# A change to a kernel

A Trainium2 kernel in Tile. Each change is traced through the code before it is run; then its result is given, and at the end why.

## The inputs

The reference program's inputs, by name, type and shape:

~~~text
x: float32 [2708, 512]
adj: float32 [2708, 2708]
L1_gnn_Wks: float32 [8, 512, 64]
L1_gnn_Wqs: float32 [8, 512, 64]
L1_gnn_Wvs: float32 [8, 512, 64]
L1_gnn_Wo: float32 [8, 64, 512]
L2_gnn_W1: float32 [512, 512]
L2_gnn_b1: float32 [512]
L2_gnn_W3: float32 [512, 512]
L2_gnn_b3: float32 [512]
L2_gnn_Wf: float32 [512, 512]
L2_gnn_bf: float32 [512]
L3_gnn_W: float32 [512, 512]
L3_gnn_b: float32 [512]
~~~

## The kernel

This version passes the check below. Parts that the changes do not touch are left out, as marked.

~~~python
from contextlib import ExitStack
from functools import partial
import concourse.bass as bass
import concourse.tile as tile
from concourse import mybir
from concourse.masks import make_identity
from concourse._compat import with_exitstack
FP = mybir.dt.float32
FR = mybir.dt.float32r
BF = mybir.dt.bfloat16
HF = mybir.dt.float16
U32 = mybir.dt.uint32
U8 = mybir.dt.uint8
I32 = mybir.dt.int32
AF = mybir.ActivationFunctionType
ALU = mybir.AluOpType
AX = mybir.AxisListType
PSUM = bass.MemoryType.PSUM
DRAM = bass.MemoryType.DRAM
P = 128
LN_EPS = 1e-5
NORM_EPS = 1e-12
MASK_SCALE = 1e16
SCORE_MAX = 1e8
SHIFT = 4096.0
UP = 1.0 + 2.0**-13
EPS12 = 2.0**-12
DENSE = 6
LEAD = 3
CHUNKS = (0, 10, 9, 8, 7, 7, 7, 7, 6, 6, 6, 6, 6, 6, 6, 5, 6, 5, 5, 5, 5, 2)
# ... lines 31 to 50 left out
):
    nc = tc.nc
    N, D = x.shape
    H, _, DK = wk_d.shape
    NT = (N + P - 1) // P
    NFULL = N // P
    TAIL = N - NFULL * P
    NCD = D // P
    BLK = 512
    NB = (N + BLK - 1) // BLK
    UNIT = 4
    assert N % UNIT == 0
    NCH = 8 * ((max(CHUNKS) + 7) // 8)
    NCA = max(CHUNKS)
    NCL = max(CHUNKS[LEAD:])
    def rows(t):
        return min(P, N - t * P)
    def dense_of(m):
        return 0 if m == NT - 1 else DENSE
    const = ctx.enter_context(tc.tile_pool(name="const", bufs=1))
    dram = ctx.enter_context(tc.tile_pool(name="dram", bufs=1, space=DRAM))
    ident = const.tile([P, P], FP, name="ident")
    make_identity(nc, ident)
    ones = const.tile([P, P], FP, name="ones")
    nc.gpsimd.memset(ones, 1.0)
    eps = const.tile([P, 1], FP, name="eps")
    nc.gpsimd.memset(eps, LN_EPS)
    x1 = [dram.tile([P, D], FP, name=f"x1_{t}") for t in range(NT)]
    x2 = [dram.tile([P, D], FP, name=f"x2_{t}") for t in range(NT)]
    hid = dram.tile([N + 1, D], FP, name="hid")
    hidr = dram.tile([N + 1 - DENSE * P, D], FP, name="hidr")
    y = dram.tile([N, D], FP, name="y")
    h0d = dram.tile([N + 1, D], FP, name="h0d")
    g1d = dram.tile([N + 1, D], FP, name="g1d")
    g2d = dram.tile([N + 1, D], FP, name="g2d")
    listed = [dram.tile([P, max(CHUNKS[m], 1), rows(m)], FP, name=f"lst_{m}") for m in range(NT)]
    nonzero = [
        dram.tile([P, dense_of(m) + CHUNKS[m], rows(m)], U8, name=f"nz_{m}") for m in range(NT)
    ]
    GROUP, QUAD = 3, P // 4
    NGROUP = (NT + GROUP - 1) // GROUP
    BEHIND = DENSE * P
    WIDE, LOW = (N - BEHIND) // 4, BEHIND // 2
    assert WIDE * 4 == N - BEHIND and WIDE < BLK and LOW * 2 == BEHIND
    cnt_b = dram.tile([NGROUP + 1, P, WIDE], BF, name="cnt_b")
    cnt_l = dram.tile([NGROUP + 1, P, LOW], BF, name="cnt_l")
    rank_b = dram.tile([NGROUP, P, WIDE], HF, name="rank_b")
    rank_l = dram.tile([1, N], HF, name="rank_l")
    idx = const.tile([P, NT], U32, name="idx")
    BAD_BOUND, BAD_NEG, BAD_MANY = NT, NT + 1, 2 * NT + 1
    bad = const.tile([P, 3 * NT + 1], FP, name="bad")
    nc.gpsimd.memset(bad, 0.0)
    flag = const.tile([P, 1], I32, name="flag")
    idx_g = const.tile([P, NT, NCH], U32, name="idx_g")
    rdeg = const.tile([P, NT], FP, name="rdeg")
    ones_b = const.tile([P, 1], BF, name="ones_b")
    nc.gpsimd.memset(ones_b, 1.0)
    adj_units = bass.AP(adj_t.tensor, 0, [[UNIT, N * N // UNIT], [1, UNIT]])
    def span(t):
        return slice(t * P, t * P + rows(t))
    def project(acc, hT, n, w):
        for c in range(NCD):
            nc.tensor.matmul(
                acc[:n], hT[:, c, :n], w[:, c, :], start=(c == 0), stop=(c == NCD - 1)
            )
    def load_w(pool, src, name, first=None):
        w = pool.tile([P, NCD, D], FP, name=name)
        if first:
            first(w)
        nc.sync.dma_start(out=w, in_=src.rearrange("(c p) k -> p c k", p=P))
        return w
    def norm(pool, xt, n, dst, func=AF.Identity):
        stats = pool.tile([P, nc.vector.BN_STATS_DIM], FP, name="stats")
        nc.vector.bn_stats(stats[:n], xt[:n])
        mv = pool.tile([P, nc.vector.BN_AGGR_DIM], FP, name="mv")
        nc.vector.bn_aggr(mv[:n], stats[:n])
        rstd = pool.tile([P, 1], FP, name="rstd")
        nc.scalar.activation(rstd[:n], mv[:n, 1:2], AF.Sqrt, bias=eps[:n])
        nc.vector.reciprocal(rstd[:n], rstd[:n])
        shift = pool.tile([P, 1], FP, name="shift")
        nc.vector.tensor_scalar(
            shift[:n], mv[:n, 0:1], rstd[:n], -1.0, op0=ALU.mult, op1=ALU.mult
        )
        nc.scalar.activation(dst[:n], xt[:n], func, scale=rstd[:n], bias=shift[:n])
    def transpose_relu(psum, hn, n, dst):
        pt = psum.tile([P, NCD, P], FP, name="pt")
        for c in range(NCD):
            nc.tensor.transpose(pt[:, c, :n], hn[:n, c * P : (c + 1) * P], ident[:n, :n])
        nc.scalar.activation(dst, pt[:, :, :n], AF.Relu)
    def split_b(hi, lo, s, v, scale=1.0):
        nc.scalar.activation(hi, v, AF.Copy, scale=UP * scale)
        if scale == 1.0:
            nc.vector.tensor_tensor(lo, v, hi.bitcast(FP), ALU.subtract)
        else:
            nc.vector.scalar_tensor_tensor(
                lo, v, scale, hi.bitcast(FP), op0=ALU.mult, op1=ALU.subtract
            )
        nc.vector.scalar_tensor_tensor(
            s, lo.bitcast(FP), SHIFT, hi.bitcast(FP), op0=ALU.mult, op1=ALU.add
        )
        nc.scalar.activation(lo, lo.bitcast(FP), AF.Copy, scale=-SHIFT)
    def split_w(pool, raw, tag):
        w = [pool.tile([P, NCD, D], FR, name=f"{tag}{i}") for i in range(3)]
        for c in range(NCD):
            split_b(*(part[:, c, :] for part in w), raw[:, c, :])
        return w
    short = ctx.enter_context(ExitStack())
    wset = short.enter_context(tc.tile_pool(name="wset", bufs=1))
    with tc.tile_pool(name="l0_slab", bufs=2) as slabs, tc.tile_pool(
        name="l0_h", bufs=1
    ) as hp, tc.tile_pool(name="l0_w", bufs=2) as wp, tc.tile_pool(
        name="l0_acc", bufs=2, space=PSUM
    ) as ps_acc, tc.tile_pool(name="l0_small", bufs=1, space=PSUM) as ps_small, tc.tile_pool(
        name="l0_list", bufs=3, space=PSUM
    ) as ps_list, tc.tile_pool(name="l0_tr", bufs=1, space=PSUM) as ps_tr, tc.tile_pool(
        name="l0_y", bufs=1, space=PSUM
    ) as ps_y:
        zero = wp.tile([1, D], FP, name="xt", bufs=3)
# ... lines 169 to 172 left out
        idx_a = hp.tile([P, NT, NCH], U32, name="idx_a")
        counts = hp.tile([P, GROUP, QUAD], BF, name="counts")
# ... lines 175 to 177 left out
        ahead_of = hp.tile([P, P], FP, name="ahead_of")
# ... lines 179 to 181 left out
        place_i = hp.tile([P, NCH], I32, name="place_i")
        nc.gpsimd.iota(place_i, pattern=[[P, NCH]], base=1, channel_multiplier=1)
        places = hp.tile([P, NCH], FP, name="places")
        nc.vector.tensor_copy(places, place_i)
        pending, pending_c = [], []
        def in_slab():
            return slabs.tile([P, N], FP, name="ar", bufs=3).bitcast(HF)
        def count(masks):
            ms = list(masks)
            r, g = len(ms), NGROUP if ms[0] == 0 else ms[0] // GROUP
            for num, w, first, dst in ((2, LOW, 0, cnt_l), (4, WIDE, BEHIND, cnt_b)):
                bank = ps_list.tile([P, BLK], FP, name="list")
# ... lines 194 to 205 left out
                t = hp.tile([P, w], BF, name=f"counts{num}")
# ... lines 207 to 211 left out
        def degrees():
# ... lines 213 to 215 left out
            deg = ps_list.tile([P, NT], FP, name="list")
# ... lines 217 to 226 left out
            if TAIL:
                nc.vector.reciprocal(rdeg[:TAIL, NFULL:], deg[:TAIL, NFULL:])
        def load_counts(g, r, dst):
            for num, w, first, src in ((2, LOW, 0, cnt_l), (4, WIDE, BEHIND, cnt_b)):
                nc.sync.dma_start(
                    out=dst[:, first : first + num * w].rearrange("i (b w) -> i b w", b=num),
                    in_=src[g, : num * QUAD].rearrange("(b i) w -> i b w", b=num)[:r],
                )
        def rank_blocks(ms, last_block):
            rk = hp.tile([P, WIDE], HF, name="rk")
            sums, offs = (wp.tile([P, 1], FP, name=name) for name in ("sums", "offs"))
            nc.vector.tensor_scalar(
                rk, last_block, 1.0, None, op0=ALU.min, op1=ALU.add, accum_out=sums
            )
            ahead = ps_list.tile([P, BLK], FP, name="list")
            nc.tensor.matmul(ahead[:, :1], ahead_of, sums, start=True, stop=True)
            nc.scalar.copy(offs, ahead[:, :1])
            nc.vector.tensor_tensor_scan(rk, rk, rk, offs[:, 0:1], ALU.add, ALU.max)
            nc.sync.dma_start(out=rank_b[ms[0] // GROUP], in_=rk)
# ... lines 246 to 265 left out
        def load_ranks(m):
            first = dense_of(m) * P
            num = N - first
            if first:
                ranks = slabs.tile([P, N + 1 - BEHIND], HF, name="ranks", bufs=2)
# ... lines 271 to 275 left out
                )
            else:
                ranks = in_slab()[:, : N + 1]
                nc.sync.dma_start(out=ranks[:, :N], in_=rank_l.to_broadcast([P, N]))
            ranks_of[m] = ranks
        def search(m):
# ... lines 282 to 284 left out
            end = wp.tile([P, 1], FP, name="end")
            nc.vector.tensor_scalar_add(end, ranks[:, num - 1 : num], 1.0)
            nc.vector.tensor_copy(ranks[:, num : num + 1], end)
            want = wp.tile([P, NCH], FP, name="want")
            nc.vector.tensor_scalar(want, places, end, None, op0=ALU.min)
            for c0 in range(0, CHUNKS[m], 8):
                c = slice(c0, c0 + 8)
                at = wp.tile([P, 8], U32, name="found")
# ... lines 293 to 301 left out
                node = wp.tile([P, 8], FP, name="node")
# ... lines 303 to 320 left out
        NGG = NT - DENSE
        h0 = {}
        def load_h0(ts):
            for t in ts:
                h0[t] = hp.tile([P, D], FP, name=f"h{t}")
                nc.sync.dma_start(out=h0[t][: rows(t)], in_=x[span(t)])
        def norm_h0(ts):
            for t in ts:
                n = rows(t)
                norm(wp, h0[t], n, h0[t], AF.Relu)
                nc.gpsimd.dma_start(out=h0d[span(t)], in_=h0[t][:n])
        def behind(dst, last):
            nc.vector.tensor_copy(dst, last)
        wv = wset.tile([P, NCD, D], FP, name="wa0")
        wo = wset.tile([P, NCD, D], FP, name="wa1")
        def load_values():
            for h in range(H):
                nc.sync.dma_start(
                    out=wv[:, :, h * DK : (h + 1) * DK],
                    in_=wv_d[h].rearrange("(c p) k -> p c k", p=P),
                )
            nc.sync.dma_start(out=wo, in_=wo_d.rearrange("(c p) k -> p c k", p=P))
        def value_weights():
            wvo = hp.tile([P, NCD, D], FP, name="wvo")
            wvt = wset.tile([P, NCD, D], FP, name="wa2")
            for r in range(NCD):
                pt = ps_tr.tile([P, NCD, P], FP, name="pt")
# ... lines 348 to 350 left out
            for r in range(NCD):
                acc = ps_y.tile([P, D], FP, name="yacc")
# ... lines 353 to 355 left out
        def score_bound(last):
            sq = hp.tile([P, 2], FP, name="sq")
            for i, src in enumerate((wq_d, wk_d)):
                wqk = wset.tile([P, NCD, D], FP, name=f"wa{i}")
                wqk = wqk.rearrange("p c k -> p (c k)")
                behind(wqk[:1, :1], last)
                nc.sync.dma_start(
                    out=wqk, in_=src.rearrange("h (a b) k -> (h a) (b k)", a=P // H)
                )
                nc.scalar.activation(wqk, wqk, AF.Square, accum_out=sq[:, i : i + 1])
            tot = ps_small.tile([P, P], FP, name="rb")
# ... lines 367 to 373 left out
        FIRST = list(range(LEAD, LEAD + GROUP))
        ZERO = list(range(LEAD))
        LATE = FIRST + ZERO
        masks, row, slab = {}, {}, {}
        def load_slab(m):
            n = rows(m)
            if m in slab:
                return
            slab[m] = slabs.tile([P, N], FP, name="ar", bufs=3)
            nc.sync.dma_start(out=slab[m][:n], in_=adj[m * P : m * P + n])
        def flag_negative(m, sum_sgn, cnt):
            n = rows(m)
            nc.vector.tensor_tensor(
                bad[:n, BAD_NEG + m : BAD_NEG + m + 1], sum_sgn[:n], cnt[:n], ALU.not_equal
            )
        def count_signs(m):
            sgn = slabs.tile([P, N], BF, name="sgn", bufs=GROUP)
            cnt, sum_sgn = (wp.tile([P, 1], FP, name=name, bufs=4) for name in ("cnt", "sum_sgn"))
            nc.scalar.activation(sgn, slab[m], AF.Sign, accum_out=sum_sgn)
            nc.scalar.activation(sgn, sgn, AF.Relu, accum_out=cnt)
            flag_negative(m, sum_sgn, cnt)
        def row_norm(m):
            n = rows(m)
            ar = slab[m]
            cnt, sum_sgn = (wp.tile([P, 1], FP, name=name, bufs=4) for name in ("cnt", "sum_sgn"))
            rn, deg = (wp.tile([P, 1], FP, name=name, bufs=10) for name in ("rn", "deg"))
            sgn = slabs.tile([P, N], BF, name="sgn", bufs=GROUP)
            nc.scalar.activation(sgn[:n], ar[:n], AF.Sign, accum_out=sum_sgn[:n])
            if m in LATE:
                cnt = sum_sgn
            else:
                nc.scalar.activation(sgn[:n], sgn[:n], AF.Relu, accum_out=cnt[:n])
            nc.scalar.activation(rn[:n], cnt[:n], AF.Sqrt)
            nc.vector.tensor_scalar_max(rn[:n], rn[:n], NORM_EPS)
            nc.vector.reciprocal(rn[:n], rn[:n])
            if m not in LATE:
                flag_negative(m, sum_sgn, cnt)
            masks[m], row[m] = sgn, (rn, deg, cnt)
        def row_sum(m):
            n = rows(m)
            ar = slab[m]
            rn, deg, cnt = row[m]
            rsum = wp.tile([P, 1], FP, name="rsum")
            nc.scalar.activation(ar[:n], ar[:n], AF.Copy, accum_out=rsum[:n])
            nc.vector.scalar_tensor_tensor(
                deg[:n], cnt[:n], rn[:n], rsum[:n], op0=ALU.mult, op1=ALU.add
            )
            nc.vector.reciprocal(deg[:n], deg[:n])
        def attended(m):
# ... lines 423 to 426 left out
            top = wp.tile([P, 8], FP, name="top")
            nc.vector.max(top[:n], ar[:n])
            at_top = wp.tile([P, 8], U32, name="at_top")
# ... lines 430 to 438 left out
        def gather_adj(m):
            n, num = rows(m), CHUNKS[m]
            for c0 in range(0, num, NCL):
                k = min(NCL, num - c0)
                ac = slabs.tile([P, NCL, P], FP, name="ac", bufs=3)
                for c in range(k):
                    nc.gpsimd.indirect_dma_start(
                        out=ac[:, c, :n],
                        out_offset=None,
                        in_=adj_units,
# ... lines 449 to 452 left out
                if m < LEAD:
                    nc.gpsimd.dma_start(out=listed[m][:, c0 : c0 + k], in_=ac[:, :k, :n])
            gathers[m] = ac[:, :k, :n]
        def gather_rows(m):
            gs = []
            for c in range(CHUNKS[m]):
                g = hp.tile([P, D], FP, name=f"h{DENSE + gather_slot[0] % NGG}")
# ... lines 460 to 478 left out
        def load_block(m, ts):
            n, k = rows(m), rows(ts[0])
            at = slabs.tile([P, PIECE0, P], FP, name="at", bufs=3)
            nc.sync.dma_start(
                out=at[:k, : len(ts), :n],
                in_=adj_t[
                    ts[0] * P : ts[0] * P + k * len(ts), m * P : m * P + n
                ].rearrange("(t p) m -> p t m", p=k),
            )
            return at, k
        def incidence(m):
            n = rows(m)
            rn = row[m][0]
            dg = wp.tile([P, P], FP, name="dg")
            nc.vector.tensor_scalar(dg[:n, :n], ident[:n, :n], rn[:n], None, op0=ALU.mult)
            rb = ps_small.tile([P, P], FP, name="rb")
            nc.tensor.matmul(rb[:, :n], ones[:n], dg[:n, :n], start=True, stop=True)
            def add_head(inc, a, k, num):
                nc.vector.scalar_tensor_tensor(
                    inc,
                    a,
                    0.0,
                    rb[:k, :n].unsqueeze(1).to_broadcast([k, num, n]),
                    op0=ALU.is_gt,
                    op1=ALU.mult,
                )
                nc.vector.tensor_tensor(inc, inc, a, ALU.add)
# ... lines 506 to 510 left out
            for ts in pieces:
                at, k = blocks.pop(m) if m in blocks else load_block(m, ts)
                d = (slice(0, k), slice(0, len(ts)), slice(0, n))
                inc = slabs.tile([P, PIECE0, P], FP, name="inc", bufs=3)
                add_head(inc[d], at[d], k, len(ts))
                pairs += [(inc[:k, i, :n], h0[t][:k]) for i, t in enumerate(ts)]
            if m >= LEAD:
                ac, gs = gathers.pop(m)
                pending.append(lambda: nc.sync.dma_start(out=listed[m], in_=ac))
                inc = slabs.tile([P, NCL, P], FP, name="incl")[:, : CHUNKS[m], :n]
# ... lines 521 to 531 left out
        def do_next(num=1):
            for job in todo[:num]:
                if job.func is search and job.args[0] not in ranks_of:
                    load_ranks(job.args[0])
                job()
                if job.func is search:
                    listable.add(job.args[0])
            del todo[:num]
            if todo and todo[0].func is search and todo[0].args[0] not in ranks_of:
                load_ranks(todo[0].args[0])
# ... lines 542 to 566 left out
        def gathers_to(m):
            while near[0] <= min(m + 1, NT - 1) and near[0] in listable:
                gather_adj(near[0])
                near[0] += 1
            while far[0] <= min(m, near[0] - 1):
                gather_rows(far[0])
                far[0] += 1
        def after(m, hn):
            n = rows(m)
            hT = wp.tile([P, NCD, P], FP, name="hT")
            transpose_relu(ps_tr, hn, n, hT[:, :, :n])
            yacc = ps_y.tile([P, D], FP, name="yacc")
            project(yacc, hT, n, wvo)
            yo = wp.tile([P, D], FP, name="yo")
            nc.scalar.copy(yo[:n], yacc[:n])
            pending.append(
                lambda: nc.sync.dma_start(out=y[m * P : m * P + n], in_=yo[:n])
            )
        def load_x(m):
            n = rows(m)
            xs[m] = wp.tile([P, D], FP, name="xt", bufs=3)
            nc.sync.dma_start(out=xs[m][:n], in_=x[m * P : m * P + n])
        def store(m, xt):
            n = rows(m)
            pending.append(lambda: nc.sync.dma_start(out=x1[m][:n], in_=xt[:n]))
        def flush_counts():
            for issue in pending_c:
                issue()
            pending_c.clear()
        def flush():
            flush_counts()
            for issue in pending:
                issue()
            pending.clear()
# ... lines 601 to 609 left out
        incs, hns, xs = {0: incidence(0)}, {}, {}
# ... lines 611 to 619 left out
        for m in range(NT):
# ... lines 621 to 628 left out
            acc = ps_acc.tile([P, D], FP, name="acc")
# ... lines 630 to 643 left out
            hns[m] = wp.tile([P, D], FP, name="hn")
# ... lines 645 to 673 left out
    gp = short.enter_context(tc.tile_pool(name="g", bufs=1))
    wsetb = short.enter_context(tc.tile_pool(name="wsetb", bufs=1))
    ap = short.enter_context(tc.tile_pool(name="ap", bufs=2))
    wp = short.enter_context(tc.tile_pool(name="wp", bufs=2))
    ps_a = short.enter_context(tc.tile_pool(name="ps_a", bufs=2, space=PSUM))
    ps_t = short.enter_context(tc.tile_pool(name="ps_t", bufs=2, space=PSUM))
    ps_p = short.enter_context(tc.tile_pool(name="ps_p", bufs=1, space=PSUM))
    NGG = 8
    NSLOT = NT - 2
# ... lines 683 to 686 left out
    x3_last = dram.tile([P, D], FP, name="x3_last")
    idx_h = gp.tile([P, NT, NCA], U32, name="idx_h")
    NMARK = DENSE + NCA
    gather_slot = [0]
    def gathered():
        name = f"gg{gather_slot[0] % NGG}"
        gather_slot[0] += 1
        return gp.tile([P, D], FP, name=name)
    def sum_banks(dst, main, mixed, n):
        nc.scalar.activation(dst[:n], main[:n], AF.Copy, scale=1.0 - EPS12)
        nc.vector.scalar_tensor_tensor(
            dst[:n], mixed[:n], EPS12, dst[:n], op0=ALU.mult, op1=ALU.add
        )
    def sum_banks_scaled(dst, main, mixed, n):
        nc.scalar.activation(dst[:n], main[:n], AF.Copy, scale=SHIFT - 1.0)
        nc.vector.tensor_tensor(dst[:n], mixed[:n], dst[:n], ALU.add)
    def relu_parts(v, n):
        pt = ps_t.tile([P, NCD, P], FP, name="pt")
        for c in range(NCD):
            nc.tensor.transpose(pt[:, c, :n], v[:n, c * P : (c + 1) * P], ident[:n, :n])
        hi, lo, s = (
            wp.tile([P, NCD, P], FR, name=f"v_{part}") for part in ("hi", "lo", "s")
# ... lines 709 to 718 left out
    def project3(parts, n, w, pool=None, names=("main", "mixed")):
        hi, lo, s = parts
        whi, wlo, ws = w
        main, mixed = ((pool or ps_p).tile([P, D], FP, name=name) for name in names)
        for acc, a, b, first, last in (
            (main, hi, whi, True, False),
            (main, lo, wlo, False, True),
            (mixed, s, ws, True, True),
        ):
            for c in range(NCD):
                nc.tensor.matmul(
                    acc[:n],
                    a[:, c, :n],
                    b[:, c, :],
                    start=first and c == 0,
                    stop=last and c == NCD - 1,
                )
        return main, mixed
    PIECE = 3
    dense = [list(range(t, min(t + PIECE, DENSE))) for t in range(0, DENSE, PIECE)]
    others = [list(range(t, min(t + PIECE, NFULL))) for t in range(DENSE, NFULL, PIECE)]
    if TAIL:
        others.append([NFULL])
    def load_piece(m, ts):
        n, k = rows(m), rows(ts[0])
        raw = ap.tile([P, PIECE, P], FP, name="raw", bufs=3)
        nc.sync.dma_start(
            out=raw[:k, : len(ts), :n],
            in_=adj_t[ts[0] * P : ts[0] * P + k * len(ts), m * P : m * P + n].rearrange(
                "(t p) m -> p t m", p=k
            ),
        )
        return raw[:k, : len(ts), :n], k
    def load_listed(m):
        ac = ap.tile([P, NCA, P], FP, name="ac")[:, : CHUNKS[m], : rows(m)]
        nc.sync.dma_start(out=ac, in_=listed[m])
        return ac
    def gather(m, gd, gs=None, index=idx_g):
        gs = gs or [gathered() for _ in range(CHUNKS[m])]
        for c in range(CHUNKS[m]):
            nc.gpsimd.indirect_dma_start(
                out=gs[c],
                out_offset=None,
                in_=gd[:, :],
                in_offset=bass.IndirectOffsetOnAxis(ap=index[:, m, c : c + 1], axis=0),
            )
        return gs
    def aggregate(m, parts, shifted, gd, marked):
        n = rows(m)
        whole, num = dense_of(m), CHUNKS[m]
        if marked:
            nz = ap.tile([P, NMARK, P], U8, name="nz", bufs=3)
            def mark(i, a):
                k, ts = a.shape[:2]
                nc.scalar.activation(nz[:k, i : i + ts, :n], a, AF.Sign)
        main = ps_a.tile([P, D], FP, name="agg") if dense_of(m) else None
        mixed = ps_a.tile([P, D], FP, name="aggs")
        chunks = []
        if num:
            ac = load_listed(m)
            chunks = [(ac[:, c, :], g) for c, g in enumerate(gather(m, gd))]
            if marked:
                mark(whole, ac)
        for ts in dense if dense_of(m) else []:
            gs = [parts(t) for t in ts]
            raw, k = load_piece(m, ts)
            hi, lo, s = (
                ap.tile([P, PIECE, P], FR, name=f"a_{part}") for part in ("hi", "lo", "s")
            )
            d = (slice(0, k), slice(0, len(ts)), slice(0, n))
            if marked:
                mark(ts[0], raw)
            nc.scalar.activation(hi[d], raw, AF.Copy, scale=UP)
            nc.vector.tensor_tensor(lo[d], raw, hi[d].bitcast(FP), ALU.subtract)
            nc.vector.scalar_tensor_tensor(
                s[d], lo[d].bitcast(FP), SHIFT, hi[d].bitcast(FP), op0=ALU.mult, op1=ALU.add
            )
            for i, t in enumerate(ts):
                ghi, glo, gs_ = gs[i]
                first, last = t == 0, t == DENSE - 1
                for acc, a, b, st, sp in (
                    (main, hi, ghi, first, False),
                    (main, lo, glo, False, last),
                    (mixed, s, gs_, first, False),
                ):
                    nc.tensor.matmul(acc[:n], a[:k, i, :n], b[:k], start=st, stop=sp)
        if chunks:
            for c, (a, g) in enumerate(chunks):
# ... lines 807 to 812 left out
                )
        else:
            for ts in others:
                gs = [shifted(t) for t in ts]
                raw, k = load_piece(m, ts)
                for i, t in enumerate(ts):
                    nc.tensor.matmul(
                        mixed[:n], raw[:, i, :], gs[i][:k], start=False, stop=(t == NT - 1)
                    )
        if marked:
            nc.sync.dma_start(out=nonzero[m], in_=nz[:, : whole + num, :n])
        return main, mixed
    def aggregated(m, parts, shifted, gd, bias, marked=False):
        n = rows(m)
        u = wp.tile([P, D], FP, name="u")
        main, mixed = aggregate(m, parts, shifted, gd, marked)
        if dense_of(m):
            sum_banks(u, main, mixed, n)
            nc.vector.tensor_add(u[:n], u[:n], bias[:n])
        else:
            nc.vector.scalar_tensor_tensor(
                u[:n], mixed[:n], EPS12, bias[:n], op0=ALU.mult, op1=ALU.add
            )
        return relu_parts(u, n)
    def g_parts(t):
        return [gp.tile([P, D], FR, name=f"g{part}{t}") for part in ("hi", "lo", "s")]
    def load_bias(src, name):
        row = wsetb.tile([P, D], FP, name=name)
        nc.sync.dma_start(out=row, in_=src.unsqueeze(0).to_broadcast([P, D]))
        return row
    bias1 = load_bias(b1_d, "bias0")
    bias3 = load_bias(b3_d, "bias1")
    xs, ys, g1, g1p = {}, {}, {}, {}
    AHEAD = 9
    def fetch(t):
        n = rows(t)
        xs[t] = gp.tile([P, D], FP, name=f"slot{t % AHEAD}")
        nc.sync.dma_start(out=xs[t][:n], in_=x1[t][:n])
        ys[t] = gp.tile([P, D], FP, name=f"slot{AHEAD + t % AHEAD}")
        nc.gpsimd.indirect_dma_start(
            out=ys[t][:n],
            out_offset=None,
            in_=y[:, :],
            in_offset=bass.IndirectOffsetOnAxis(ap=idx[:n, t : t + 1], axis=0),
        )
    def first_product(t):
        if t in g1:
            return g1[t]
        n = rows(t)
        xt, hn = xs[t], ys[t]
        nc.vector.tensor_add(xt[:n], xt[:n], hn[:n])
        nc.sync.dma_start(out=x2[t][:n], in_=xt[:n])
        norm(wp, xt, n, hn)
        if t + AHEAD < NT:
            fetch(t + AHEAD)
        banks = (ps_a, ("agg", "aggs")) if t % 2 else ()
        main, mixed = project3(relu_parts(hn, n), n, w1, *banks)
        go = wp.tile([P, D], FP, name="go")
        sum_banks_scaled(go, main, mixed, n)
        nc.sync.dma_start(out=g1d[span(t)], in_=go[:n])
        g1[t] = go
        return go
    def first_parts(t):
        if t not in g1p:
            go = first_product(t)
            g1p[t] = g_parts(t)
            split_b(*g1p[t], go, EPS12)
        return g1p[t]
    for t in range(min(AHEAD, NT)):
        fetch(t)
    w3 = split_w(wsetb, wr, "wb")
    wr = load_w(wset, wf_d, "wr")
    for m in order_m:
        n = rows(m)
        parts = aggregated(m, first_parts, first_product, g1d, bias1, marked=True)
        if m == 0:
            wf = split_w(wset, wr, "wa")
            wr = load_w(wset, w_d, "wr")
        main, mixed = project3(parts, n, w3)
        go = wp.tile([P, D], FP, name="go")
# ... lines 893 to 897 left out
    def second_product(t):
        if t not in g2:
            n = rows(t)
            g2[t] = gp.tile([P, D], FP, name=f"slot{t % NSLOT}")
            nc.sync.dma_start(out=g2[t][:n], in_=g2d[span(t)])
        return g2[t]
    def second_parts(t):
        if t not in g2p:
            go = second_product(t)
            g2p[t] = g_parts(t)
            split_b(*g2p[t], go, EPS12)
        return g2p[t]
    def split_h(hi, ht, n):
        nc.scalar.copy(hi[:n], ht[:n])
        lo = ht[:n].bitcast(FR)
        nc.vector.tensor_tensor(lo, ht[:n], hi[:n].bitcast(FP), ALU.subtract)
        return hi[:n], lo
    halves = {}
    def hidden(t):
        if t not in halves:
            n = rows(t)
            ht = gp.tile([P, D], FP, name=f"glo{t}")
            nc.sync.dma_start(out=ht[:n], in_=hid[span(t)])
            halves[t] = split_h(gp.tile([P, D], FR, name=f"ghi{t}"), ht, n)
        return halves[t]
    def room():
        quad = wset.tile([P, NCD, D], FP, name="wr")
        for c in range(NCD):
            yield quad[:, c, :]
        i = 0
        while True:
            for _ in range(NGG):
                yield gathered()
            quad = wsetb.tile([P, NCD, D], FP, name=f"wb{i % 3}")
            i += 1
            for c in range(NCD):
                yield quad[:, c, :]
    places_h, part_slot = room(), [0]
    def part_room():
        name = ("v_hi", "v_lo", "v_s")[part_slot[0] % 3]
        part_slot[0] += 1
        return wp.tile([P, NCD, P], FR, name=name).rearrange("p c k -> p (c k)")
    FULL = (0, 1)
    listed_h, marks, banks = {}, {}, {}
    def gather_h(m):
        whole, num = dense_of(m), CHUNKS[m]
        nz = marks[m] = ap.tile([P, NMARK, P], U8, name="nz", bufs=3)
        nc.sync.dma_start(out=nz[:, : whole + num, : rows(m)], in_=nonzero[m])
        gd, index = (hidr, idx_h) if whole else (hid, idx_g)
        listed_h[m] = gather(m, gd, [next(places_h) for _ in range(num)], index)
    def bank_h(m):
        if m not in banks:
            banks[m] = ps_a.tile([P, D], FP, name=("agg", "aggs")[len(opened) % 2])
            opened.append(m)
        return banks[m]
    opened, tallies = [], {}
    def add_h(m, a, b, total):
        i = tallies[m] = tallies.get(m, 0) + 1
        nc.tensor.matmul(
            bank_h(m)[: rows(m)], a, b, start=(i == 1), stop=(i == total)
        )
    def products_of(m):
        return 2 * (dense_of(m) + CHUNKS[m])
    def whole_h(m, t0=0, t1=DENSE):
        n = rows(m)
        t1 = min(t1, dense_of(m))
        for ts in (range(t, min(t + PIECE, t1)) for t in range(t0, t1, PIECE)):
            mask = ap.tile([P, PIECE, P], FR, name="a_hi" if t1 - t0 > 1 else "a_s")
            nc.vector.tensor_copy(
                mask[:, : len(ts), :n], marks[m][:, ts[0] : ts[-1] + 1, :n]
            )
            for i, t in enumerate(ts):
                for half in hidden(t):
                    add_h(m, mask[:, i, :n], half, products_of(m))
    def listed_products(m):
        n = rows(m)
        whole, num = dense_of(m), CHUNKS[m]
        mask = ap.tile([P, NCA, P], FR, name="ac")[:, :num, :n]
        nc.scalar.copy(mask, marks[m][:, whole : whole + num, :n])
        for c, g in enumerate(listed_h.pop(m)):
            for half in split_h(part_room(), g, P):
                add_h(m, mask[:, c, :], half, products_of(m))
    def finish_h(m):
        n = rows(m)
        if m == NFULL:
            xo = wp.tile([P, D], FP, name="go")
            nc.sync.dma_start(out=xo[:n], in_=x3_last[:n])
        else:
            xo = x3.pop(m)
        nc.vector.scalar_tensor_tensor(
            xo[:n], banks.pop(m)[:n], rdeg[:n, m : m + 1], xo[:n], op0=ALU.mult, op1=ALU.add
        )
        nc.sync.dma_start(out=out[m * P : m * P + n], in_=xo[:n])
    full_h = {}
    def load_full():
        for i, t0 in enumerate(range(DENSE, NT, NCD)):
            quad = wset.tile([P, NCD, D], FP, name=("wa0", "wa1", "wa2", "wr")[i])
            for t in range(t0, min(t0 + NCD, NT)):
                nc.sync.dma_start(out=quad[: rows(t), t - t0, :], in_=hid[span(t)])
                full_h[t] = quad[:, t - t0, :]
    def full_steps(m, name):
        n = rows(m)
        total = 2 * DENSE + sum(map(len, others))
        banks[m] = ps_p.tile([P, D], FP, name=name)
        for t0 in range(0, DENSE, PIECE):
            mask, k = load_piece(m, list(range(t0, t0 + PIECE)))
            high = ap.tile([P, PIECE, P], FR, name="a_lo")
# ... lines 1005 to 1018 left out
    FIRST = 2
    for m in order_2:
# ... lines 1021 to 1032 left out
        z = wp.tile([P, D], FP, name="u")
# ... lines 1034 to 1036 left out
        if m == NFULL:
            xt = wp.tile([P, D], FP, name="u")
        else:
            place = {order_2[-1]: "gs0", NSLOT: f"slot{order_2[-1]}"}.get(m, f"slot{m}")
            xt = x3[m] = gp.tile([P, D], FP, name=place)
# ... lines 1042 to 1047 left out
        go = wp.tile([P, D], FP, name="go")
# ... lines 1049 to 1054 left out
    def in_steps():
        for i, m in enumerate(FULL):
            yield from full_steps(m, ("main", "mixed")[i % 2])
    steps = in_steps()
    AHEAD = 3
# ... lines 1060 to 1063 left out
    for i, m in enumerate(order_3):
# ... lines 1065 to 1076 left out
        if i == 1:
            some = wp.tile([P, 1], FP, name="some", bufs=1)
            nc.vector.tensor_reduce(some, bad, AX.X, ALU.add)
            tot = ps_t.tile([P, 1], FP, name="pt")
# ... lines 1081 to 1087 left out
    x3 = [dram.tile([P, D], FP, name=f"x3_{t}") for t in range(NT)]
    with tc.If(general > 0):
        with tc.tile_pool(name="l0_g", bufs=2) as gp, tc.tile_pool(
            name="l0_gh", bufs=1
        ) as hp, tc.tile_pool(name="l0_gps", bufs=2, space=PSUM) as ps:
            hs = []
            for t in range(NT):
                n = rows(t)
                xt = gp.tile([P, D], FP, name="xt")
                nc.sync.dma_start(out=xt[:n], in_=x[t * P : t * P + n])
                h = hp.tile([P, D], FP, name=f"h{t}")
                norm(gp, xt, n, h, AF.Relu)
                hs.append(h)
            for m in range(NT):
                n = rows(m)
                cols = slice(m * P, m * P + n)
                ar = gp.tile([P, N], FP, name="ar")
                nc.sync.dma_start(out=ar[:n], in_=adj[cols])
                pos = gp.tile([P, N], FP, name="pos", bufs=1)
                nc.vector.tensor_scalar(pos[:n], ar[:n], 0.0, None, op0=ALU.is_gt)
                rsum, cnt, rn = (
                    gp.tile([P, 1], FP, name=name) for name in ("rsum", "cnt", "rn")
# ... lines 1110 to 1115 left out
                dg = gp.tile([P, P], FP, name="dg")
                nc.vector.tensor_scalar(dg[:n, :n], ident[:n, :n], rn[:n], None, op0=ALU.mult)
                rb = ps.tile([P, P], FP, name="rb")
# ... lines 1119 to 1123 left out
                acc = ps.tile([P, D], FP, name="acc")
                for t in range(NT):
                    k = rows(t)
                    at = gp.tile([P, P], FP, name="at", bufs=4)
                    nc.sync.dma_start(out=at[:k, :n], in_=adj_t[t * P : t * P + k, cols])
                    inc = gp.tile([P, P], FP, name="inc")
# ... lines 1130 to 1136 left out
                xt = gp.tile([P, D], FP, name="xt")
# ... lines 1138 to 1142 left out
        with tc.tile_pool(name="l1_qkv", bufs=1) as qkvp:
            qT = qkvp.tile([P, NCD, N], FP, name="qT")
            kT = qkvp.tile([P, NCD, N], FP, name="kT")
            v = qkvp.tile([P, NT, D], FP, name="v")
            wo = load_w(qkvp, wo_d, "wo")
            qk_scale = float(DK) ** -0.5
            with tc.tile_pool(name="l1_pw", bufs=1) as pwp, tc.tile_pool(
                name="l1_ph", bufs=2
            ) as php, tc.tile_pool(name="l1_px", bufs=3) as pxp, tc.tile_pool(
                name="l1_pps", bufs=2, space=PSUM
            ) as ps_tr, tc.tile_pool(name="l1_pacc", bufs=4, space=PSUM) as ps_acc:
                wq, wk, wv = (
                    pwp.tile([P, NCD, D], FP, name=name) for name in ("wq", "wk", "wv")
# ... lines 1156 to 1162 left out
                for b in range(NB):
                    c0 = b * BLK
                    nb = min(BLK, N - c0)
                    hT = php.tile([P, NCD, BLK], FP, name="hT")
                    tiles = range(c0 // P, (c0 + nb + P - 1) // P)
                    for t in tiles:
                        n = rows(t)
                        o = t * P - c0
                        xt = pxp.tile([P, D], FP, name="xt")
                        nc.sync.dma_start(out=xt[:n], in_=x1[t][:n])
                        hn = pxp.tile([P, D], FP, name="hn")
                        norm(pxp, xt, n, hn)
                        transpose_relu(ps_tr, hn, n, hT[:, :, o : o + n])
                    for dst, w, scale in ((kT, wk, None), (qT, wq, qk_scale)):
                        for oc in range(NCD):
                            acc = ps_acc.tile([P, BLK], FP, name="acc")
# ... lines 1179 to 1190 left out
                    for t in tiles:
                        n = rows(t)
                        acc = ps_acc.tile([P, D], FP, name="acc")
                        project(acc, hT[:, :, t * P - c0 : t * P - c0 + n], n, wv)
                        nc.any.tensor_copy(v[:n, t, :], acc[:n])
            with tc.tile_pool(name="l1_bias", bufs=2) as bp, tc.tile_pool(
                name="l1_p", bufs=2
            ) as pp, tc.tile_pool(name="l1_pT", bufs=3) as ptp, tc.tile_pool(
                name="l1_x", bufs=1
            ) as xp, tc.tile_pool(name="l1_st", bufs=4) as stp, tc.tile_pool(
                name="l1_s", bufs=2, space=PSUM
            ) as ps_s, tc.tile_pool(name="l1_t", bufs=2, space=PSUM) as ps_t, tc.tile_pool(
                name="l1_o", bufs=1, space=PSUM
            ) as ps_o, tc.tile_pool(name="l1_y", bufs=1, space=PSUM) as ps_y:
                SW = 2 * BLK
                for m in range(NT):
                    n = rows(m)
                    cols = slice(m * P, m * P + n)
                    bias = bp.tile([P, N], FP, name="bias")
# ... lines 1210 to 1214 left out
                    sums = stp.tile([P, H], FP, name="sums")
                    acc_o = ps_o.tile([P, D], FP, name="acc_o")
                    for h in range(H):
                        oc, r0 = divmod(h * DK, P)
                        p = pp.tile([P, N], FP, name="p")
                        for s0 in range(0, N, SW):
                            sw = min(SW, N - s0)
                            s = ps_s.tile([P, SW], FP, name="s")
# ... lines 1223 to 1234 left out
                        nmax = stp.tile([P, 1], FP, name="nmax")
# ... lines 1236 to 1240 left out
                        for t0 in range(0, NT, 4):
                            ts = range(t0, min(t0 + 4, NT))
                            pt = ps_t.tile([P, 4, P], FP, name="pt")
                            pT = ptp.tile([P, 4, P], FP, name="pT")
# ... lines 1245 to 1264 left out
                    rs = stp.tile([P, H], FP, name="rs")
                    nc.vector.reciprocal(rs[:n], sums[:n])
                    o = xp.tile([P, D], FP, name="o")
# ... lines 1268 to 1273 left out
                    po = ps_y.tile([P, NCD, P], FP, name="y")
# ... lines 1275 to 1278 left out
                    oT = xp.tile([P, NCD, P], FP, name="oT")
                    nc.scalar.copy(oT[:, :, :n], po[:, :, :n])
                    yp = ps_y.tile([P, D], FP, name="y")
                    project(yp, oT, n, wo)
                    yo = xp.tile([P, D], FP, name="yo", bufs=2)
                    nc.vector.tensor_copy(yo[:n], yp[:n])
                    nc.sync.dma_start(out=y[cols], in_=yo[:n])
        with ExitStack() as gen:
            atp = gen.enter_context(tc.tile_pool(name="at", bufs=2))
            wp = gen.enter_context(tc.tile_pool(name="wp", bufs=3))
            hp = gen.enter_context(tc.tile_pool(name="hp", bufs=2))
            cntp = gen.enter_context(tc.tile_pool(name="cntp", bufs=1))
            ps_a = gen.enter_context(tc.tile_pool(name="ps_a", bufs=1, space=PSUM))
            ps_p = gen.enter_context(tc.tile_pool(name="ps_p", bufs=2, space=PSUM))
            l2 = gen.enter_context(ExitStack())
            gp = l2.enter_context(tc.tile_pool(name="g", bufs=2))
            wts = l2.enter_context(tc.tile_pool(name="wts", bufs=1))
# ... lines 1296 to 1299 left out
            b1, b3 = (wts.tile([P, NCD], FP, name=name) for name in ("b1", "b3"))
            nc.sync.dma_start(out=b1, in_=b1_d.rearrange("(c p) -> p c", p=P))
            nc.sync.dma_start(out=b3, in_=b3_d.rearrange("(c p) -> p c", p=P))
            bf, bl = (wts.tile([P, D], FP, name=name) for name in ("bf", "bl"))
            nc.sync.dma_start(out=bf, in_=bf_d.unsqueeze(0).to_broadcast([P, D]))
            nc.sync.dma_start(out=bl, in_=b_d.unsqueeze(0).to_broadcast([P, D]))
            degp = cntp.tile([P, NT, NB], FP, name="degp")
            nc.gpsimd.memset(degp, 0.0)
            GRP = 3
# ... lines 1309 to 1311 left out
            def adj_blocks(c0, nb):
                for g in groups:
                    a = atp.tile([P, GRP, BLK], FP, name="a")
# ... lines 1315 to 1327 left out
            def node_tiles(c0, nb):
                return range(c0 // P, (c0 + nb + P - 1) // P)
            def norm_project(xt, n, wmat, dst, bias=None):
                hn = wp.tile([P, D], FP, name="hn")
                norm(wp, xt, n, hn)
                hT = hp.tile([P, NCD, P], FP, name="hTt")
                transpose_relu(ps_p, hn, n, hT[:, :, :n])
                acc = ps_p.tile([P, D], FP, name="pj")
                project(acc, hT, n, wmat)
                if bias is None:
                    nc.vector.tensor_copy(dst, acc[:n])
                else:
                    nc.vector.tensor_add(dst, acc[:n], bias[:n])
            def aggregate_relu(g, bias, c0, nb, block, count):
                accs = [ps_a.tile([P, BLK], FP, name=f"agg{c}") for c in range(NCD)]
                for t, k, a in adj_blocks(c0, nb):
                    if count:
                        nz = wp.tile([P, BLK], FP, name="nz", bufs=2)
# ... lines 1346 to 1362 left out
                hT = hp.tile([P, NCD, BLK], FP, name="hT")
# ... lines 1364 to 1368 left out
            g1 = gp.tile([P, NT, D], FP, name="g")
            for t in range(NT):
                n = rows(t)
                xt = wp.tile([P, D], FP, name="xt")
                nc.sync.dma_start(out=xt[:n], in_=x1[t][:n])
                yt = wp.tile([P, D], FP, name="z")
                nc.sync.dma_start(out=yt[:n], in_=y[t * P : t * P + n])
                xo = wp.tile([P, D], FP, name="xo", bufs=4)
# ... lines 1377 to 1379 left out
            g2 = gp.tile([P, NT, D], FP, name="g")
            for block in range(NB):
# ... lines 1382 to 1384 left out
                for t in node_tiles(c0, nb):
                    n = rows(t)
                    acc = ps_p.tile([P, D], FP, name="pj")
                    project(acc, hT[:, :, t * P - c0 : t * P - c0 + n], n, w3)
                    nc.vector.tensor_copy(g2[:n, t, :], acc[:n])
            for block in range(NB):
# ... lines 1391 to 1394 left out
                for t in node_tiles(c0, nb):
                    n = rows(t)
                    xt = wp.tile([P, D], FP, name="xt")
                    nc.sync.dma_start(out=xt[:n], in_=x2[t][:n])
                    acc = ps_p.tile([P, D], FP, name="pj")
                    project(acc, hT[:, :, t * P - c0 : t * P - c0 + n], n, wf)
                    z = wp.tile([P, D], FP, name="z")
                    nc.vector.tensor_add(z[:n], acc[:n], bf[:n])
                    nc.scalar.activation(z[:n], z[:n], AF.Tanh)
                    xo = wp.tile([P, D], FP, name="xo", bufs=4)
# ... lines 1405 to 1407 left out
                for t, xo in xs.items():
                    n = rows(t)
                    ht = wp.tile([P, D], FP, name="z")
# ... lines 1411 to 1413 left out
            halves = gen.enter_context(tc.tile_pool(name="halves", bufs=1))
            hi = halves.tile([P, NT, D], FR, name="hi")
            lo = halves.tile([P, NT, D], FR, name="lo")
            for t in range(NT):
                n = rows(t)
                ht = wp.tile([P, D], FP, name="z")
# ... lines 1420 to 1424 left out
            rdeg = cntp.tile([P, NT], FP, name="rdeg_g")
            nc.vector.tensor_reduce(rdeg, degp, AX.X, ALU.add)
            nc.vector.reciprocal(rdeg, rdeg)
            for block in range(NB):
# ... lines 1429 to 1431 left out
                accs = {t: ps_a.tile([P, D], FP, name=f"agg{t - nodes[0]}") for t in nodes}
                xs = {}
                for t in nodes:
                    xs[t] = wp.tile([P, D], FP, name="x3t", bufs=4)
                    nc.sync.dma_start(out=xs[t][: rows(t)], in_=x3[t][: rows(t)])
                for t, k, a in adj_blocks(c0, nb):
                    nz = wp.tile([P, BLK], FR, name="mask", bufs=2)
# ... lines 1439 to 1449 left out
                for m in nodes:
                    n = rows(m)
                    xo = wp.tile([P, D], FP, name="xo", bufs=4)
# ... lines 1453 to 1456 left out
_INS = [
# ... lines 1458 to 1461 left out
def kernel(**inputs):
# ... lines 1463 to 1473 left out
    for name in _INS:
        a = _np.ascontiguousarray(given[name])
        arrays[f"in_{name}_dram"] = a
        args.append(nc.dram_tensor(f"in_{name}_dram", a.shape, _mybir.dt.from_np(a.dtype), kind="ExternalInput").ap())
    shape, dtype = given["x"].shape, _np.dtype("float32")
    args.append(nc.dram_tensor("out_0_dram", shape, _mybir.dt.from_np(dtype), kind="ExternalOutput").ap())
# ... lines 1480 to 1484 left out
~~~

## The check

Each version is built for the chip and then run in the instruction-level simulator with its race detector on. The run must end, and the outputs must be finite and agree with the reference within bounds. A version can fail by a data race, a semaphore race, a deadlock, NaN or inf, wrong values, a read of memory that it has not written, or a refusal by the build. The simulator fills memory that was never written with NaN and refuses most reads of bytes that still belong to an earlier tile. Tile gives a tile its slot at its first write; tiles of one tag take their slots in the order in which the code first writes them, while other ready work may be reordered; a deadlock over slots is found when the kernel is built. The race detector takes semaphore waits and drains, with what follows from them, as order. Queue order serves between TensorE's matmuls and transposes, except in the row-tile case below; on another engine it does not order a compute instruction's write after an earlier compute instruction's read, whatever the distance. It also counts as data races, when nothing orders them, two engines on one PSUM bank and 32-partition quadrant, reads included; two matmuls from different row tiles of one tiling mode into one bank and quadrant; and two Pool instructions in which different Q7 cores both read or both write the same 16 partitions, the cores being counted from each operand's start partition. A wait on an engine's compute instruction covers its earlier compute instructions. Most reads of SBUF or PSUM bytes last written under another tensor's name are refused, padding included.

## Change 1, to the kernel above

~~~diff
--- before.py
+++ after.py
@@ -113,6 +113,8 @@
             nc.tensor.matmul(
                 acc[:n], hT[:, c, :n], w[:, c, :], start=(c == 0), stop=(c == NCD - 1)
             )
+    def behind(dst, last):
+        nc.vector.tensor_copy(dst, last)
     def load_w(pool, src, name, first=None):
         w = pool.tile([P, NCD, D], FP, name=name)
         if first:
@@ -329,8 +331,6 @@
                 n = rows(t)
                 norm(wp, h0[t], n, h0[t], AF.Relu)
                 nc.gpsimd.dma_start(out=h0d[span(t)], in_=h0[t][:n])
-        def behind(dst, last):
-            nc.vector.tensor_copy(dst, last)
         wv = wset.tile([P, NCD, D], FP, name="wa0")
         wo = wset.tile([P, NCD, D], FP, name="wa1")
         def load_values():
@@ -401,6 +401,7 @@
             nc.scalar.activation(sgn[:n], ar[:n], AF.Sign, accum_out=sum_sgn[:n])
             if m in LATE:
                 cnt = sum_sgn
+                nc.vector.tensor_scalar_max(cnt[:n], cnt[:n], 0.0)
             else:
                 nc.scalar.activation(sgn[:n], sgn[:n], AF.Relu, accum_out=cnt[:n])
             nc.scalar.activation(rn[:n], cnt[:n], AF.Sqrt)
@@ -739,9 +740,12 @@
     others = [list(range(t, min(t + PIECE, NFULL))) for t in range(DENSE, NFULL, PIECE)]
     if TAIL:
         others.append([NFULL])
+    not_before = []
     def load_piece(m, ts):
         n, k = rows(m), rows(ts[0])
         raw = ap.tile([P, PIECE, P], FP, name="raw", bufs=3)
+        for last in not_before:
+            behind(raw[:1, 0, :1], last[:1, :1])
         nc.sync.dma_start(
             out=raw[:k, : len(ts), :n],
             in_=adj_t[ts[0] * P : ts[0] * P + k * len(ts), m * P : m * P + n].rearrange(
@@ -751,6 +755,8 @@
         return raw[:k, : len(ts), :n], k
     def load_listed(m):
         ac = ap.tile([P, NCA, P], FP, name="ac")[:, : CHUNKS[m], : rows(m)]
+        for last in not_before:
+            behind(ac[:1, 0, :1], last[:1, :1])
         nc.sync.dma_start(out=ac, in_=listed[m])
         return ac
     def gather(m, gd, gs=None, index=idx_g):
@@ -844,11 +850,14 @@
     bias3 = load_bias(b3_d, "bias1")
     xs, ys, g1, g1p = {}, {}, {}, {}
     AHEAD = 9
+    SOON = 2
     def fetch(t):
         n = rows(t)
         xs[t] = gp.tile([P, D], FP, name=f"slot{t % AHEAD}")
+        ys[t] = gp.tile([P, D], FP, name=f"slot{AHEAD + t % AHEAD}")
+        if t >= SOON:
+            behind(xs[t][:1, :1], ys[t - SOON][:1, :1])
         nc.sync.dma_start(out=xs[t][:n], in_=x1[t][:n])
-        ys[t] = gp.tile([P, D], FP, name=f"slot{AHEAD + t % AHEAD}")
         nc.gpsimd.indirect_dma_start(
             out=ys[t][:n],
             out_offset=None,
@@ -881,11 +890,13 @@
     for t in range(min(AHEAD, NT)):
         fetch(t)
     w3 = split_w(wsetb, wr, "wb")
-    wr = load_w(wset, wf_d, "wr")
+    ys_first = ys[0]
     for m in order_m:
         n = rows(m)
+        not_before[:] = [ys_first] if m < 3 else []
         parts = aggregated(m, first_parts, first_product, g1d, bias1, marked=True)
         if m == 0:
+            wr = load_w(wset, wf_d, "wr", lambda w: behind(w[:1, 0, :1], g1[NFULL][:1, :1]))
             wf = split_w(wset, wr, "wa")
             wr = load_w(wset, w_d, "wr")
         main, mixed = project3(parts, n, w3)
~~~

### Trace

1. The diff, in order.
 - `behind` moves from the layer-0 scope to the function scope, with the same body (VectorE `tensor_copy`).
 - `row_norm`: for `m in LATE`, an in-place VectorE `tensor_scalar_max` on `cnt` (tag `sum_sgn`, [n,1]).
 - `load_piece`: for each tile in `not_before`, a 1x1 copy into `raw` (tag `raw`, bufs=3) before its DMA.
 - `load_listed`: the same into `ac` (tag `ac`, bufs=2).
 - `fetch`: `ys[t]` is created before the DMA of `xs[t]`. For t >= 2 a 1x1 copy goes from `ys[t-2]` into `xs[t]` (tags `slot0` to `slot17`, pool `g`, bufs=1).
 - Before the loop, `ys_first = ys[0]`. In the loop `not_before[:] = [ys_first] if m < 3 else []`.
 - The load of `wf_d` into `wr` moves into `m == 0`, after `aggregated`, with a 1x1 copy from `g1[NFULL]` first.

2. Moving `behind`. `score_bound` calls `behind(wqk[:1, :1], last)` and finds the outer definition by closure. The body names only `nc`, set at the top. Closed.

3. `row_norm`. For LATE blocks, `cnt = sum_sgn` is written over [:n] by the Sign activation's accumulator output, then clamped by VectorE, then read by ScalarE Sqrt. All are accesses to one tile, so Tile tracks RAW and WAW. An fp32 SBUF operand with an immediate is legal. Is the sign check blinded? `flag_negative` is skipped for LATE here, and `count_signs` takes fresh `cnt` and `sum_sgn` tiles. For non-negative rows the sum is already >= 0, so the value stays the same. Closed.

4. Sizes. `WIDE < BLK` with `WIDE = (N - 768)/4` gives N < 2816 = 22*128. `CHUNKS` has 22 entries and is indexed by m up to NT-1, and `adj` piece and tail handling fit NT = 22, NFULL = 21, with a tail. `AHEAD = 9` at this point.

5. `fetch`, first trips. t=0 and t=1 have no copy. t=2: `behind(xs[2][:1,:1], ys[0][:1,:1])`, with `ys[0]` written by its gather in fetch(0). The DMA into `xs[2]` then overwrites the copied element, and Tile orders the WAW. Middle trip t=9, called from `first_product(0)` after `norm(wp, xt, n, hn)`: it reads `ys[7]`, gathered in fetch(7) and not yet replaced. Last, t=21: it reads `ys[19]`, written in fetch(19). Each of these reads comes before the tag's next tile: `ys[7]` is replaced by `ys[16]`, requested in `first_product(7)`. Creating `ys[t]` earlier gives no slot, since the slot comes at the first write. Closed.

6. The `wr` load. At that place `w3 = split_w(wsetb, wr, "wb")` has used the old `wr`. The new one is first written after `aggregated(0)`. `g1[NFULL]` must exist and its `go` tile (pool `wp`, bufs=2) must still hold its slot. m=0 has `CHUNKS[0] = 0`, so it goes through `others`, whose last piece is `[NFULL]`. Product 21 is therefore the last `go` made, and the lambda runs before the loop's own `go`. Closed.

7. `load_listed` and `load_piece` read `ys_first`. Which tile is it? `ys[0]` has tag `slot{9 + 0 % 9}` = `slot9`. `ys[9]` has tag `slot{9 + 9 % 9}` = `slot9`, and `ys[18]` too. Pool `g` has bufs=1, so the three share one slot in turn. Question: is the last read of `ys_first` before the first write of `ys[9]`?

8. In program order it is not. For m=0, `gs = [parts(t) for t in ts]` with ts = 0,1,2 runs `first_product(0)`, which calls `fetch(9)`, and only then comes `load_piece(0, [0,1,2])` with its read of `ys_first`. Further reads follow in every piece of m=0, and for m=1 and m=2 as well, because of `m < 3`.

9. Can reordering save it? The slot of `ys[0]` is freed when all of its accessors have run, the reads of m=2 included. The gather of `ys[9]`, its first write, must wait for that. For the first piece alone it could: products 1 and 2 use `ys[1]` and `ys[2]`, so the copy into `raw` can run while the gather waits. The later reads need a closer look.

10. Which block is first? The lines giving `order_m` are left out. But every block except m=0 gathers rows of `g1d`, which are written inside `first_product`, and m=0 is the one with no chunks, visiting all tiles directly. The new `g1[NFULL]` under `m == 0` also needs that pass to have run. So m=1 and m=2 follow m=0 wherever their gathers are to find data.

11. Count the `raw` tiles, bufs=3, first written in code order. m=0: R0 = tiles 0-2, R1 = 3-5, R2 = 6-8, R3 = 9-11, R4 = 12-14, R5 = 15-17, R6 = 18-20, R7 = [21]. m=1 begins at R8 and m=2 at R10.
 - R8's first write is `behind(raw[:1, 0, :1], ys_first)`. It comes after R6's first write.
 - Three slots mean that R6 can be written only once an earlier tile's slot is freed, and with R0 to R5 before it, at least one of R3, R4, R5 must be released.
 - R3 is read by matmuls with `gs[i]` = `g1[9]`, `g1[10]`, `g1[11]`. `g1[9]` comes from `ys[9]`. Release of R4 or R5 needs products 12 to 17, and their matmuls stand behind R3's in the accumulation into `mixed`.
 - `ys[9]` needs `slot9`, which needs the release of `ys[0]`, which needs R8's copy.
 The loop is closed: ys[9] gather -> release of ys[0] -> copy into R8 -> slot from R3 -> matmul with g1[9] -> ys[9] gather.

12. Does a second route avoid `raw`? Even without R8, the gathers of m=1 read `g1d` rows of all products, but the copies in `load_listed` depend only on `ac`, so those are free. The `raw` chain is enough by itself, and no printed line gives another buffer for `ys[9]`. `fetch` replaces the dictionary entry `ys[0]`? No: it sets `ys[9]`, and `ys_first` stays the old tile object with later readers.

13. Weighing. The other new accesses close: the copies in `fetch` by step 5, the `wr` copy by step 6, the clamp by step 3. The retained `ys_first` is a cycle over slots that exists on every schedule, since slots of `raw` go in code order and `slot9` has one buffer. The build should find it while assigning slots, before any value is computed. A stale read of `slot9` would be the other reading, but release depends on all accessors, so waiting comes first. The forecast is a deadlock.

Verdict before the run: it deadlocks (chance of passing: 5 in 100).

### Result

The version deadlocked.

~~~text
DeadlockException: Deadlock detected!
Tile bias0_7494 (needed by I-7495, InstDMACopy from kernel.py::847) is waiting for a slot of tag 'bias0' (without tag= or offset=, a tile's tag is its name) of pool 'wsetb' (bufs=1); all of that tag's slots are held by bias0_4029.
Tile slot9_4130 (needed by I-4135, InstDMACopy from kernel.py::861) is waiting for a slot of tag 'slot9' (without tag= or offset=, a tile's tag is its name) of pool 'g' (bufs=1); all of that tag's slots are held by slot9_4034.
Tile slot10_4696 (needed by I-4701, InstDMACopy from kernel.py::861) is waiting for a slot of tag 'slot10' (without tag= or offset=, a tile's tag is its name) of pool 'g' (bufs=1); all of that tag's slots are held by slot10_4185.
Tile slot11_4744 (needed by I-4749, InstDMACopy from kernel.py::861) is waiting for a slot of tag 'slot11' (without tag= or offset=, a tile's tag is its name) of pool 'g' (bufs=1); all of that tag's slots are held by slot11_4240.
Tile slot12_4798 (needed by I-4803, InstDMACopy from kernel.py::861) is waiting for a slot of tag 'slot12' (without tag= or offset=, a tile's tag is its name) of pool 'g' (bufs=1); all of that tag's slots are held by slot12_4314.
Tile slot0_4647 (needed by I-4649, InstTensorCopy from kernel.py::117) is waiting for a slot of tag 'slot0' (without tag= or offset=, a tile's tag is its name) of pool 'g' (bufs=1); all of that tag's slots are held by slot0_4129.
Tile slot1_4695 (needed by I-4697, InstTensorCopy from kernel.py::117) is waiting for a slot of tag 'slot1' (without tag= or offset=, a tile's tag is its name) of pool 'g' (bufs=1); all of that tag's slots are held by slot1_4184.
Tile raw_5173 (needed by I-5174, InstTensorCopy from kernel.py::117) is waiting for a slot of tag 'raw' (without tag= or offset=, a tile's tag is its name) of pool 'ap' (bufs=3); all of that tag's slots are held by raw_4779, raw_4915, raw_5044.
[cut]
~~~

## Trying a fix

Step 11 found the cycle; the run meets it earlier. `slot9_4130` (`ys[9]`) waits for `slot9_4034` (`ys[0]`), held by the later `behind` reads of `ys_first`. By allocation order, `raw_5173` is R6, waiting on R3 to R5. The message is cut. `ys_first` needs storage outside `slot9`.

~~~diff
--- before.py
+++ after.py
@@ -891,5 +891,6 @@
         fetch(t)
     w3 = split_w(wsetb, wr, "wb")
-    ys_first = ys[0]
+    ys_first = gp.tile([P, 1], FP, name="ys_first")
+    behind(ys_first[:1, :1], ys[0][:1, :1])
     for m in order_m:
         n = rows(m)
~~~

The single copy reads `ys[0]` before `first_product(0)` overwrites it, so `slot9` is released without any `raw` tile, and every later guard reads a tile with a tag of its own. The guards still wait for the first gather. The copies in `fetch` read tiles two ahead and close no cycle. The new tile adds one small padded slot to pool `g`, whose free space is not printed. A fault in the moved `wr` load could still show, but none is visible. Chance of passing: 86 in 100.

The patched version passed the check.

The patched version passed; it was not run on a chip. The patch cures the fault for the check and keeps the change's guards, at the price of one small slot; `wsetb`, also with bufs=1, would likely serve too. "read tiles two ahead" is false: `ys[t - SOON]` was fetched two trips before. "every later guard" holds for `not_before` alone, since `fetch` still reads `ys`. The moved `wr` load passed with the rest and was not tested alone.

## Why change 1 failed

The rule, from the message and the checker's statement, is that a slot waits until all of its holder's accessors are done, those traced later included, while tiles of one tag are first written in code order. Before the change, `ys[0]` had its last use in `first_product(0)`, and a `raw` tile's first write was its DMA, which read nothing from pool `g`.

On a chip. The build stops while the instructions are being ordered, so no program exists and nothing reaches a chip.

The trace in hindsight. The forecast was right and its cause is the real one. Steps 7 and 8 decided it, and their tags and order hold. Step 11 closes the circle two pieces later than needed, at R8 instead of R6: its "copy into R8 -> slot from R3" is false as a direct edge, since the first slot freed goes to R6. R6's own copy already reads `ys_first`, so m=0 alone locks. Its counts of eight pieces and three slots hold. Step 10 inferred the order of blocks because `order_m` is not printed; the ids agree with m=0 first. The pass of the patched version shows that the clamp, `fetch` and the `wr` load bring no fault that the check finds, though none was tested alone.

To carry over. When a change adds late reads of a tile, check whether the tile that is to take its slot next is needed for work that must finish before any one of those reads can run, be it for want of a slot or of data.
